# A change to a kernel

A Trainium2 kernel in raw Bass. Each change is traced through the code before it is run; then its result is given, and at the end why.

## The inputs

From the reference program:

~~~python
kernel_name = 'mk_vit_tower_d4_tok_img1024_r4_1d1927'
~~~

The reference program's inputs, by name, type and shape:

~~~text
x: float32 [16, 3, 96, 96]
L0_tok_cls_token: float32 [1, 1, 256]
L0_tok_cls_pos_embedding: float32 [1, 1, 256]
L0_tok_ln1_g: float32 [768]
L0_tok_ln1_b: float32 [768]
L0_tok_W: float32 [768, 256]
L0_tok_bias: float32 [256]
L0_tok_ln2_g: float32 [256]
L0_tok_ln2_b: float32 [256]
L0_attn_Wq: float32 [256, 256]
L0_attn_bq: float32 [256]
L0_attn_Wk: float32 [256, 256]
L0_attn_bk: float32 [256]
L0_attn_Wv: float32 [256, 256]
L0_attn_bv: float32 [256]
L0_attn_Wo: float32 [256, 256]
L0_attn_bo: float32 [256]
L0_attn_Weq: float32 [256, 256]
L0_attn_beq: float32 [256]
L0_attn_Wek: float32 [256, 256]
L0_attn_bek: float32 [256]
L0_attn_amp_w: float32 [16, 256]
L0_attn_amp_b: float32 [16]
L0_attn_ph_w: float32 [16, 256]
L0_attn_ph_b: float32 [16]
L0_attn_mix_w: float32 [16, 16, 16]
L0_attn_mix_b: float32 [16, 16]
L0_attn_ln_g: float32 [256]
L0_attn_ln_b: float32 [256]
L0_ffn_router_weight: float32 [16, 256]
L0_ffn_router_bias: float32 [16]
L0_ffn_gate_up_proj: float32 [16, 256, 512]
L0_ffn_gate_up_bias: float32 [16, 512]
L0_ffn_down_proj: float32 [16, 256, 256]
L0_ffn_down_bias: float32 [16, 256]
L1_attn_wq: float32 [2, 256, 128]
L1_attn_wk: float32 [2, 256, 128]
L1_attn_wv: float32 [2, 256, 128]
L1_attn_wo: float32 [2, 128, 256]
L1_ffn_Wr: float32 [256, 8]
L1_ffn_W1: float32 [8, 256, 352]
L1_ffn_W2: float32 [8, 256, 352]
L1_ffn_W3: float32 [8, 352, 256]
L2_attn_Wq: float32 [256, 256]
L2_attn_bq: float32 [256]
L2_attn_Wk: float32 [256, 256]
L2_attn_bk: float32 [256]
L2_attn_Wv: float32 [256, 256]
L2_attn_bv: float32 [256]
L2_attn_Wo: float32 [256, 256]
L2_attn_bo: float32 [256]
L2_ffn_w_ln1: float32 [256]
L2_ffn_w_ln2: float32 [256]
L2_ffn_W_kvd: float32 [256, 64]
L2_ffn_W_qd: float32 [256, 64]
L2_ffn_W_ku: float32 [64, 128]
L2_ffn_W_qu: float32 [64, 128]
L2_ffn_W_vu: float32 [64, 256]
L2_ffn_W_ropeq: float32 [64, 128]
L2_ffn_W_ropek: float32 [256, 128]
L2_ffn_W_o: float32 [256, 256]
L2_ffn_Wg_s: float32 [256, 256]
L2_ffn_Wu_s: float32 [256, 256]
L2_ffn_Wd_s: float32 [256, 256]
L2_ffn_Wg_r: float32 [7, 256, 256]
L2_ffn_Wu_r: float32 [7, 256, 256]
L2_ffn_Wd_r: float32 [7, 256, 256]
L2_ffn_W_router: float32 [256, 7]
L2_ffn_routing_bias: float32 [7]
L3_attn_in_proj_weight: float32 [768, 256]
L3_attn_in_proj_bias: float32 [768]
L3_attn_out_proj_weight: float32 [256, 256]
L3_attn_out_proj_bias: float32 [256]
L3_ffn_router_w: float32 [8, 256]
L3_ffn_w1: float32 [8, 256, 1024]
L3_ffn_w2: float32 [8, 1024, 256]
~~~

## The kernel

This version passes the check below. Parts that the changes do not touch are left out, as marked.

~~~python
from contextlib import ExitStack
import numpy as np
import concourse.bass as bass
from concourse import mybir
F32 = mybir.dt.float32
F32R = mybir.dt.float32r
U32 = mybir.dt.uint32
ALU = mybir.AluOpType
ACT = mybir.ActivationFunctionType
AX = mybir.AxisListType
P = 128
IMAGES, SEQ, D = 16, 37, 256
# ... lines 13 to 20 left out
KT = D // P
# ... lines 22 to 30 left out
L1_E, L1_HID, L1_PAD = 8, 352, 384
L2_E = 8
L3_E, L3_FF, L3_TOP = 8, 1024, 2
CHUNK = TOKENS * L3_TOP // L3_E
# ... lines 35 to 42 left out
WEIGHTS = {
# ... lines 44 to 46 left out
    "l1": [(n, KT * D) for n in ("l1_q", "l1_k", "l1_v", "l1_o")] + [("l1_router", KT * L1_E)],
    "l2": [(n, KT * D) for n in ("l2_q", "l2_k", "l2_v", "l2_o")],
# ... lines 49 to 54 left out
LATER_AT, LATER_COLS = offsets(WEIGHTS["l2"] + WEIGHTS["mla"])
# ... lines 56 to 63 left out
ROW_AT, ROW_COLS = offsets([
# ... lines 65 to 145 left out
def ordered(eng, sem, start=0):
# ... lines 147 to 169 left out
def build(nc, a, out):
    with ExitStack() as ctx:
        names = set()
        retired = []
        def sb(name, shape, dt=F32, where=ctx):
            return where.enter_context(nc.sbuf_tensor(name, shape, dt))
        def sem(name, where=None):
            assert name not in names
            names.add(name)
            if where is None:
                return ctx.enter_context(nc.semaphore(name))
            retired.append(nc.alloc_semaphore(name))
            return retired[-1]
# ... lines 183 to 189 left out
        row_sb = sb("row_sb", [P, ROW_COLS])
# ... lines 191 to 202 left out
        def row(name, n=None):
            at, width = ROW_AT[name]
            return row_sb[:, at:at + (n or width)]
        def const(name):
            at, width = CONST_AT[name]
            return const_sb[:, at:at + width]
# ... lines 209 to 218 left out
        def group_stats(dve, link, signal, wait, bufs, src, tiles, s_var, rms=False, parts=1):
# ... lines 220 to 341 left out
        def tokens():
            with ExitStack() as st:
# ... lines 344 to 369 left out
                with nc.Block() as block:
                    @block.sync
                    def _(sp):
# ... lines 373 to 379 left out
                        sp.dma_start(row_sb[:, FIRST_ROW:], a["rows"][:, FIRST_ROW:]
# ... lines 381 to 384 left out
                    def _(act):
# ... lines 386 to 390 left out
                        for t in range(TILES):
                            patches(act, t, t % 2 == 1)
                            if t == 2:
                                act.dma_start(rows3[2:3, :], a["rows"][:, ROW_AT["tok_b"][0]:ROW_AT["tok_b"][0] + D])\
                                    .then_inc(s_tokb, 16)
                                act.dma_start(row_sb[:, 0:FIRST_ROW],
# ... lines 397 to 755 left out
        def project(tag, layer, jobs, v_terms, v_bias=None, v_tm=None, pads=(), between=None, prepare=None, then=None, layers=(), made=True):
# ... lines 757 to 760 left out
            RING = 4
# ... lines 762 to 765 left out
            with ExitStack() as st:
# ... lines 767 to 772 left out
                s_unit, s_v, s_vout, s_vd, s_pads, s_t, s_sum = (
                    sem(f"{tag}_{n}", st) for n in ("unit", "v", "vout", "vd", "pads", "t", "sum"))
# ... lines 775 to 1365 left out
        def tiled_experts(tag, w_in, E, top, widths, router, bias=None, clipped=False, down_b=None,
                          dense=None, source=None, then=None, after=None):
            NT = (TOKENS * top + E * (P - 1)) // P
            RING, ROWS, YS = 4, 4, 3
            S, first = (0, 0) if dense is None else (TILES, 1)
            source = xn if source is None else source
            MT, H = len(widths), sum(widths)
# ... lines 1373 to 1377 left out
            full = [m for m in range(MT) if widths[m] == P]
            parts = [(P, 0, len(full) * P)] + [(widths[m], m * P, (m + 1) * P) for m in range(MT) if widths[m] < P]
            NP = len(parts)
            y_rows = nc.dram_tensor(f"{tag}_y_scratch", [NT * P + top * PADDED, D], F32).ap()
            with ExitStack() as st:
# ... lines 1383 to 1395 left out
                if dense is None:
                    down_w, s_dw, down_ready = sb(f"{tag}_down_w", [P, E, MT * D], where=st), sem(f"{tag}_dw", st), 16
# ... lines 1398 to 1416 left out
                xg_tm = sb(f"{tag}_xg_tm", [P, ROWS, D], where=st)
                xg_fm = sb(f"{tag}_xg_fm", [P, 2, KT, P], where=st)
                gate_sb = sb(f"{tag}_gate_sb", [P, 2, MT * P], where=st)
                hid = sb(f"{tag}_hid", [P, 2, MT * P], where=st)
                y_tm = sb(f"{tag}_y_tm", [P, YS, D], where=st)
# ... lines 1422 to 1425 left out
                up_sb = sb(f"{tag}_up_sb", [P, 2, MT * P], where=st) if clipped else None
# ... lines 1427 to 1439 left out
                s_xt, s_xfm, s_gate, s_up, s_silu, s_hid, s_down, s_ytm, s_add, s_diag, s_sum = (
                    sem(f"{tag}_{n}", st) for n in ("xt", "xfm", "gate", "up", "silu", "hid", "down", "ytm", "add", "diag", "sum"))
# ... lines 1442 to 1445 left out
                s_x = [sem(f"{tag}_x{u}", st) for u in range(ROWS)]
                s_y = [sem(f"{tag}_y{u}", st) for u in range(YS)]
                s_back = [sem(f"{tag}_back{t}", st) for t in range(TILES)]
                vector, gpsimd, tensor, scalar = norm_parts(h, xn, follow=values_of(after, value_terms(f"{after}_v")))
# ... lines 1450 to 1454 left out
                def bring_back(eng, tiles):
                    for u in range(YS):
                        eng.wait_ge(s_y[u], 16 * len(range(u, NT, YS)))
# ... lines 1458 to 1460 left out
                with nc.Block() as block:
                    @block.sync
                    def _(sp):
                        sp.dma_start(x_dram.rearrange("(t p) d -> p t d", p=P), source[:, :, :]).then_inc(s_xd, 16)
                        if dense is None:
                            sp.dma_start(down_w[:, :, :],
                                         a[w_in][:, :, width:width + MT * D].rearrange("e p n -> p e n"))\
                                .then_inc(s_dw, 16)
                        sp.wait_ge(s_expert, 1)
                        for n in range(NT):
                            if n >= RING:
                                if clipped:
                                    sp.wait_ge(s_least, MT * (n - RING + 1))
                                    sp.wait_ge(s_upb, MT * (n - RING + 1))
# ... lines 1475 to 1486 left out
                    def _(pool):
# ... lines 1488 to 1506 left out
                        def gather(n):
                            pool.indirect_dma_start(xg_tm[:, n % ROWS, :], None, x_dram,
                                                    bass.IndirectOffsetOnAxis(ap=rows_u[:, n, 0:1], axis=0))\
                                .then_inc(s_x[n % ROWS], 16)
                        for n in range(ROWS):
                            gather(n)
                        pool.wait_ge(s_to, 1)
                        for n in range(NT + 2):
                            if n + ROWS < NT:
                                pool.wait_ge(s_xt, n + 1)
                                gather(n + ROWS)
                            if n >= 2:
                                e = n - 2
                                pool.wait_ge(s_ytm, S + e + 1)
                                pool.indirect_dma_start(y_rows, bass.IndirectOffsetOnAxis(ap=rows_u[:, e, 1:2], axis=0),
                                                        y_tm[:, e % YS, :], None).then_inc(s_y[e % YS], 16)
# ... lines 1523 to 1525 left out
                    def _(pe):
# ... lines 1527 to 1565 left out
                        def turn(n):
                            pe.wait_ge(s_x[n % ROWS], 16 * (n // ROWS + 1))
                            if n >= 2:
                                pe.wait_ge(s_xfm, x_steps * (n - 1))
                            for k in range(KT):
                                mm = pe.transpose(ps[:, 2 + n % 2, k * P:(k + 1) * P],
                                                  xg_tm[:, n % ROWS, k * P:(k + 1) * P], ident)
# ... lines 1573 to 1585 left out
                        for n in range(S + NT + 1):
# ... lines 1587 to 1589 left out
                            elif r < NT:
# ... lines 1591 to 1593 left out
                                w_n, x_n = ring[:, r % RING, :], xg_fm[:, r % 2, :, :]
                            if r < NT:
                                for which, s_made in ((0, s_gate), (1, s_up)):
                                    if n >= 1:
                                        if clipped:
                                            pe.wait_ge(s_upb if which else s_least, MT * n)
                                        else:
                                            pe.wait_ge(s_hid if which else s_silu, NP * n)
                                    for m in range(MT):
# ... lines 1603 to 1616 left out
                            if n >= 1:
# ... lines 1618 to 1621 left out
                                for m in range(MT):
# ... lines 1623 to 1627 left out
                                    mm = pe.matmul(ps[:, 4 + e % 2, 0:D], hid[0:widths[m], e % 2, m * P:(m + 1) * P],
                                                   own, start=(m == 0), stop=(m == MT - 1))
# ... lines 1630 to 1646 left out
                    def _(act):
# ... lines 1648 to 1661 left out
                        def copy_x(n):
# ... lines 1663 to 1665 left out
                            if dense is None:
                                act.activation(xg_fm[:, n % 2, :, :].rearrange("p k r -> p (k r)"),
                                               ps[:, 2 + n % 2, 0:KT * P], ACT.Copy).then_inc(s_xfm, 1)
                                return
                            for k in range(KT):
                                act.activation(xg_fm[:, n % 2, k, :], ps[:, 2 + n % 2, k * P:(k + 1) * P], ACT.Copy,
# ... lines 1672 to 1674 left out
                        for n in range(S + NT + 1):
# ... lines 1676 to 1678 left out
                            if n < NT and clipped:
                                act.wait_ge(s_least, MT * (n + 1))
# ... lines 1681 to 1685 left out
                                for m in range(MT):
                                    c = bias_at + MT + m
# ... lines 1688 to 1700 left out
                            if n >= 1:
# ... lines 1702 to 1705 left out
                                else:
                                    slot, turn = (e - S) % YS, (e - S) // YS
# ... lines 1708 to 1716 left out
                    def _(dve):
# ... lines 1718 to 1754 left out
                        def hidden(n):
# ... lines 1756 to 1759 left out
                            for rows, c0, c1 in parts:
                                dve.tensor_tensor(hid[0:rows, n % 2, c0:c1], ps[0:rows, 1, c0:c1],
# ... lines 1762 to 1880 left out
                        for n in range(NT):
                            if clipped:
# ... lines 1883 to 1885 left out
                                for m in range(MT):
# ... lines 1887 to 1890 left out
                                dve.wait_ge(s_upb, MT * (n + 1))
# ... lines 1892 to 1897 left out
                                dve.scalar_tensor_tensor(out=hid[:, n % 2, :], in0=up_sb[:, n % 2, :], scalar=1.0,
# ... lines 1899 to 1933 left out
        def column_experts(tag, held, w_in, E, top, H, R, gu_by, dn_by, after, ahead=()):
            G = P // R
            NS = -(-((TOKENS * top + E * (R - 1)) // R) // G)
            NT = NS * G
            ROWS, YS = 4, 3
            MT = -(-H // P)
            GU = 2 * KT * H
            CE = E + E % 2
            ROUND = float(3 * 2 ** 22)
            steps = -(-TOKENS // R)
            w_all, s_all, all_ready = held
            y_rows = nc.dram_tensor(f"{tag}_y_scratch", [NS * P + top * PADDED, D], F32).ap()
            with ExitStack() as st:
                lg = sb(f"{tag}_lg", [P, TILES, E], where=st)
                red = sb(f"{tag}_red", [P, TILES], where=st)
                probs = sb(f"{tag}_probs", [P, TILES, E], where=st)
                tables = sb(f"{tag}_tables", [P, 2, P], F32R, where=st)
                chosen = sb(f"{tag}_chosen", [P, TILES + 1, CE], F32R, where=st)
                pick = sb(f"{tag}_pick", [P, top, TILES, E], where=st)
                picked = sb(f"{tag}_picked", [P, top, TILES, E], where=st)
                over = sb(f"{tag}_over", [P, E, steps], where=st)
                upto = sb(f"{tag}_upto", [P, E, E], where=st)
                count, ends, starts = (sb(f"{tag}_{n}", [P, E], where=st) for n in ("count", "ends", "starts"))
                past = sb(f"{tag}_past", [NT, E], where=st)
                number = sb(f"{tag}_number", [NT, 1], where=st)
                tile_e = sb(f"{tag}_tile_e", [NT, 1], U32, where=st)
                at_e = sb(f"{tag}_at_e", [P, TILES, E], where=st)
                at = sb(f"{tag}_at", [P, top * TILES], where=st)
                nearest = sb(f"{tag}_nearest", [P, top * TILES], where=st)
                slot_of = sb(f"{tag}_slot_of", [P, top * TILES], where=st)
                row_of = sb(f"{tag}_row_of", [P, top * TILES], where=st)
                hits = sb(f"{tag}_hits", [P, top, TILES, P], F32R, where=st)
                room = w_sb[:, FIRST_COLS:FIRST_COLS + top * TILES * P]
                diag = room.rearrange("p (n r) -> p n r", r=P)
                in_slot = sb(f"{tag}_in_slot", [P, top * TILES, NS], where=st)
                marks = sb(f"{tag}_marks", [P, top * TILES, 2, NS], F32R, where=st)
                sums = sb(f"{tag}_sums", [P, 2, NS], where=st)
                spare = sb(f"{tag}_spare", [P, NS], where=st)
                to_row = sb(f"{tag}_to_row", [P, NS], where=st)
                rows_u = sb(f"{tag}_rows_u", [P, NS, 2], U32, where=st)
# ... lines 1974 to 1984 stand in the diff
                (s_chain, s_raw, s_exp, s_tables, s_zero, s_pad, s_chosen, s_cnt, s_expert, s_in, s_marks,
                 s_hits, s_sums, s_rows, s_to, s_xd) = (
                    sem(f"{tag}_r{n}", st) for n in ("chain", "raw", "exp", "tables", "zero", "pad", "chosen", "cnt",
                                                     "expert", "in", "marks", "hits", "sums", "rows", "to", "xd"))
                s_xt, s_xfm, s_gate, s_up, s_silu, s_hid, s_ht, s_hfm, s_down, s_ytm, s_diag, s_sum = (
                    sem(f"{tag}_{n}", st) for n in ("xt", "xfm", "gate", "up", "silu", "hid", "ht", "hfm", "down", "ytm",
                                                    "diag", "sum"))
                s_gu = [None] + [sem(f"{tag}_gu{c}", st) for c in range(1, G)]
                s_dn = [None] + [sem(f"{tag}_dn{c}", st) for c in range(1, G)]
                s_x = [sem(f"{tag}_x{u}", st) for u in range(ROWS)]
                s_y = [sem(f"{tag}_y{u}", st) for u in range(YS)]
                s_back = [sem(f"{tag}_back{t}", st) for t in range(TILES)]
                vector, gpsimd, tensor, scalar = norm_parts(h, xn, follow=values_of(after, value_terms(f"{after}_v")))
                real = [P if t < TILES - 1 else LAST for t in range(TILES)]
                pairs = [(i, t) for i in range(top) for t in range(TILES)]
                unit = {"dve": 1, "act": 1, "pool": 1, "sp": 16}
                mine = {who: ([c + 1 for c, w in enumerate(gu_by) if w == who],
                              [c + 1 for c, w in enumerate(dn_by) if w == who]) for who in unit}
                def gate_at(n):
                    return ps[:, 2 * (n % 2), 0:H]
                def up_at(n):
                    return ps[:, 2 * (n % 2) + 1, 0:H]
                def held_by(eng, n, c):
                    return eng.value_load(tile_e[n * G + c:n * G + c + 1, 0:1], min_val=0, max_val=E - 1)
                def whole(e, c0, c1):
                    return w_all[:, bass.ds(e, 1), c0:c1].rearrange("p e n -> p (e n)")
                def bring_back(eng, tiles):
                    for u in range(YS):
                        eng.wait_ge(s_y[u], 16 * len(range(u, NS, YS)))
                    src = y_rows[NS * P:, :].rearrange("(i t p) d -> p i t d", i=top, p=P)
                    for t in tiles:
                        eng.dma_start(back[0:real[t], :, t, :], src[0:real[t], :, t, :]).then_inc(s_back[t], 16)
                with nc.Block() as block:
                    @block.sync
                    def _(sp):
                        sp.dma_start(x_dram.rearrange("(t p) d -> p t d", p=P), xn[:, :, :]).then_inc(s_xd, 16)
                        for name in ahead:
                            load(sp, name)
                        sp.wait_ge(s_expert, 1)
                        for n in range(NS if mine["sp"][0] else 0):
                            if n >= 2:
                                sp.wait_ge(s_up, n - 1)
                            for c in mine["sp"][0]:
                                e = held_by(sp, n, c)
                                sp.dma_start(own_gu[:, c - 1, n % 2, :],
                                             a[w_in][bass.ds(e, 1), :, 0:GU].rearrange("e p n -> p (e n)"))\
                                    .then_inc(s_gu[c], 16)
                        bring_back(sp, range(0, TILES, 2))
                    @block.gpsimd
                    def _(pool):
                        pool.memset(chosen[:, TILES, :].bitcast(F32), 0.0).then_inc(s_zero, 1)
                        if MT * P > H:
                            pool.memset(hid[:, :, H:], 0.0).then_inc(s_pad, 1)
                        pool.wait_ge(s_in, 1)
                        tokens_4 = spread(const("token_no").rearrange("p (t i) -> p t i", i=2)[:, :, 0],
                                          "p (a t o) -> p a t o", [P, top, TILES, NS], a=1, o=1)
                        marks_5 = marks[:, :, :, :].rearrange("p (i t) c n -> p i t c n", i=top)
                        in_4 = in_slot[:, :, :].rearrange("p (i t) n -> p i t n", i=top)
                        pool.tensor_tensor(marks_5[:, :, :, 0, :], in_4, tokens_4, ALU.mult).then_inc(s_marks, 1)
                        pool.wait_ge(s_xd, 16)
                        pool.wait_ge(s_rows, 1)
                        def gather(n):
                            pool.indirect_dma_start(xg_tm[:, n % ROWS, :], None, x_dram,
                                                    bass.IndirectOffsetOnAxis(ap=rows_u[:, n, 0:1], axis=0))\
                                .then_inc(s_x[n % ROWS], 16)
                        for n in range(ROWS):
                            gather(n)
                        pool.wait_ge(s_to, 1)
                        for n in range(NS + 2):
                            if n + ROWS < NS:
                                pool.wait_ge(s_xt, n + 1)
                                gather(n + ROWS)
                            if n >= 2:
                                e = n - 2
                                pool.wait_ge(s_ytm, e + 1)
                                pool.indirect_dma_start(y_rows, bass.IndirectOffsetOnAxis(ap=rows_u[:, e, 1:2], axis=0),
                                                        y_tm[:, e % YS, :], None).then_inc(s_y[e % YS], 16)
                        pool.drain()
                        gpsimd(pool)
                    @block.tensor
                    def _(pe):
                        def count_chosen():
                            pe.wait_ge(s_tables, 2)
                            pe.wait_ge(s_zero, 1)
                            pe.wait_ge(s_chosen, 1)
                            flat = chosen[:, :, :].rearrange("p t e -> p (t e)")
                            wide = (TILES + 1) * CE
                            pe.matmul(ps[:, 6, 0:wide], tables[:, 0, :], flat, start=True, stop=False)
                            for j in range(1, TILES + 1):
                                mm = pe.matmul(ps[:, 6, j * CE:wide], tables[:, 1, :], flat[:, 0:wide - j * CE],
                                               start=False, stop=(j == TILES))
                            mm.then_inc(s_cnt, 1)
                        def list_rows():
                            pe.wait_ge(s_marks, 1 + top)
                            for j, (i, t) in enumerate(pairs):
                                pe.wait_ge(s_hits, i + 1)
                                mm = pe.matmul(ps[:, 7, 0:2 * NS], hits[0:real[t], i, t, :],
                                               marks[0:real[t], j, :, :].rearrange("p c n -> p (c n)"),
                                               start=(j == 0), stop=(j == len(pairs) - 1))
                            mm.then_inc(s_sums, 1)
                        def turn(n):
                            pe.wait_ge(s_x[n % ROWS], 16 * (n // ROWS + 1))
                            for k in range(KT):
                                mm = pe.transpose(ps[:, 4, (n % 2) * D + k * P:(n % 2) * D + (k + 1) * P],
                                                  xg_tm[:, n % ROWS, k * P:(k + 1) * P], ident)
                            mm.then_inc(s_xt, 1)
                        stay_awake(pe, 12)
                        count_chosen()
                        stay_awake(pe, 16)
                        list_rows()
                        stay_awake(pe, 10)
                        turn(0)
                        pe.wait_ge(s_expert, 1)
                        pe.wait_ge(s_all, all_ready)
                        whose = []
                        for n in range(NS + 2):
                            if n < NS:
                                whose.append(held_by(pe, n, 0))
                                pe.wait_ge(s_xfm, n + 1)
                                for c in range(1, G):
                                    pe.wait_ge(s_gu[c], unit[gu_by[c - 1]] * (n + 1))
                                for which, to, s_made, s_free in ((0, gate_at(n), s_gate, s_silu), (1, up_at(n), s_up, s_hid)):
                                    if n >= 2:
                                        pe.wait_ge(s_free, n - 1)
                                    for k in range(KT):
                                        c0 = (which * KT + k) * H
                                        for c in range(G):
                                            mm = pe.matmul(to[c * R:(c + 1) * R, :], xg_fm[:, n % 2, k, c * R:(c + 1) * R],
                                                           own_gu[:, c - 1, n % 2, c0:c0 + H] if c
                                                           else whole(whose[n], c0, c0 + H),
                                                           start=(k == 0), stop=(k == KT - 1))
                                    mm.then_inc(s_made, 1)
                            if 0 <= n - 1 < NS:
                                e = n - 1
                                pe.wait_ge(s_hid, e + 1)
                                if e >= 1:
                                    pe.wait_ge(s_hfm, e)
                                elif MT * P > H:
                                    pe.wait_ge(s_pad, 1)
                                for m in range(MT):
                                    mm = pe.transpose(ps[:, 5, m * P:(m + 1) * P], hid[:, e % 2, m * P:(m + 1) * P], ident)
                                mm.then_inc(s_ht, 1)
                            if n + 1 < NS:
                                turn(n + 1)
                            if n >= 2:
                                e = n - 2
                                pe.wait_ge(s_hfm, e + 1)
                                for c in range(1, G):
                                    pe.wait_ge(s_dn[c], unit[dn_by[c - 1]] * (e + 1))
                                if e >= 2:
                                    pe.wait_ge(s_ytm, e - 1)
                                for m in range(MT):
                                    for c in range(G):
                                        mm = pe.matmul(ps[c * R:(c + 1) * R, 6 + e % 2, 0:D],
                                                       hid_fm[:, e % 2, m * P + c * R:m * P + (c + 1) * R],
                                                       own_dn[:, c - 1, e % 2, m * D:(m + 1) * D] if c
                                                       else whole(whose[e], GU + m * D, GU + (m + 1) * D),
                                                       start=(m == 0), stop=(m == MT - 1))
                                mm.then_inc(s_down, 1)
                        stay_awake(pe, 28)
                        pe.wait_ge(s_ytm, NS)
                        pe.wait_ge(s_diag, len(pairs))
                        for t in range(TILES):
                            pe.wait_ge(s_back[t], 16)
# ... lines 2149 to 2156 left out
                    def _(act):
# ... lines 2158 to 2167 left out
                        def copy_x(n):
# ... lines 2169 to 2171 left out
                            act.activation(xg_fm[:, n % 2, :, :].rearrange("p k r -> p (k r)"),
# ... lines 2173 to 2177 left out
                        for n in range(NS + 2):
# ... lines 2179 to 2183 left out
                            if 0 <= n - 1 < NS:
# ... lines 2185 to 2188 left out
                                act.activation(hid_fm[:, e % 2, :], ps[:, 5, 0:MT * P], ACT.Copy).then_inc(s_hfm, 1)
                            if n + 1 < NS:
                                copy_x(n + 1)
                            if n >= 2:
                                e = n - 2
                                act.wait_ge(s_down, e + 1)
                                if e >= YS:
                                    act.wait_ge(s_y[e % YS], 16 * (e // YS))
                                act.activation(y_tm[:, e % YS, :], ps[:, 6 + e % 2, 0:D], ACT.Copy).then_inc(s_ytm, 1)
                            for c in (mine["act"][1] if n < NS else ()):
                                whose = held_by(act, n, c)
                                act.activation(own_dn[:, c - 1, n % 2, :], whole(whose, GU, GU + MT * D), ACT.Copy)\
# ... lines 2201 to 2204 left out
                    def _(dve):
# ... lines 2206 to 2233 left out
                        signal(dve.tensor_reduce(number[:, :], past[:, :], AX.X, ALU.add))
                        link(dve.scalar_tensor_tensor(out=at_e[:, :, :],
                                                      in0=spread(starts[:, :], "p (o e) -> p o e", [P, TILES, E], o=1),
                                                      scalar=float(R), in1=before, op0=ALU.mult, op1=ALU.add))
                        dve.tensor_scalar(tile_e[:, :], number[:, :], float(E - 1), None, ALU.min).then_inc(s_expert, 1)
                        link(dve.tensor_tensor(picked[:, :, :, :], pick[:, :, :, :],
                                               spread(at_e[:, :, :], "p (a t) e -> p a t e", [P, top, TILES, E], a=1),
                                               ALU.mult))
                        link(dve.tensor_reduce(at[:, :].rearrange("p (i t) -> p i t", i=top), picked[:, :, :, :], AX.X,
                                               ALU.add))
                        link(dve.tensor_scalar(nearest[:, :], at[:, :], 1.0 / P, 0.5 - 0.5 / P, ALU.mult, ALU.subtract))
                        link(dve.tensor_scalar(nearest[:, :], nearest[:, :], ROUND, None, ALU.add))
                        link(dve.tensor_scalar(slot_of[:, :], nearest[:, :], ROUND, None, ALU.subtract))
                        shape = [P, top * TILES, NS]
                        dve.tensor_tensor(in_slot[:, :, :], spread(slot_of[:, :], "p (n o) -> p n o", shape, o=1),
                                          spread(const("tile_no")[:, 0:NS], "p (a n) -> p a n", shape, a=1),
                                          ALU.is_equal).then_inc(s_in, 1)
                        link(dve.scalar_tensor_tensor(out=row_of[:, :], in0=slot_of[:, :], scalar=-float(P),
                                                      in1=at[:, :], op0=ALU.mult, op1=ALU.add))
                        shape = [P, TILES, P]
                        for i in range(top):
                            own = row_of[:, i * TILES:(i + 1) * TILES]
                            dve.tensor_tensor(hits[:, i, :, :],
                                              spread(const("within")[:, 0:P], "p (a r) -> p a r", shape, a=1),
                                              spread(own, "p (t o) -> p t o", shape, o=1), ALU.is_equal)\
                                .then_inc(s_hits, 1)
                        link(dve.tensor_reduce(red[:, :], score, AX.X, ALU.max))
                        link(dve.tensor_tensor(probs[:, :, :], score, red3, ALU.subtract))
                        dve.sem_inc(s_raw, 1)
                        dve.wait_ge(s_sums, 1)
                        sums_ps = ps[:, 7, 0:2 * NS].rearrange("p (c n) -> p c n", c=2)
                        dve.tensor_copy(rows_u[:, :, 0], sums_ps[:, 0, :]).then_inc(s_rows, 1)
                        link(dve.tensor_copy(sums[:, :, :], sums_ps))
                        signal(dve.scalar_tensor_tensor(out=to_row[:, :], in0=sums[:, 1, :], scalar=0.0,
                                                        in1=spare[:, :], op0=ALU.is_equal, op1=ALU.mult))
                        link(dve.scalar_tensor_tensor(out=sums[:, 0, :], in0=sums[:, 1, :], scalar=float(PADDED),
                                                      in1=sums[:, 0, :], op0=ALU.mult, op1=ALU.add))
                        dve.scalar_tensor_tensor(out=rows_u[:, :, 1], in0=sums[:, 0, :], scalar=float(NS * P - PADDED),
                                                 in1=to_row[:, :], op0=ALU.add, op1=ALU.add).then_inc(s_to, 1)
                        experts = {}
                        def copy_gu(n):
                            for c in mine["dve"][0]:
                                experts[n, c] = held_by(dve, n, c)
                                dve.tensor_copy(own_gu[:, c - 1, n % 2, :], whole(experts[n, c], 0, GU)).then_inc(s_gu[c], 1)
                        def copy_dn(n):
                            for c in mine["dve"][1]:
                                if n >= 2:
                                    dve.wait_ge(s_down, n - 1)
                                whose = experts[n, c] if (n, c) in experts else held_by(dve, n, c)
                                dve.tensor_copy(own_dn[:, c - 1, n % 2, :], whole(whose, GU, GU + MT * D))\
                                    .then_inc(s_dn[c], 1)
                        dve.wait_ge(s_expert, 1)
                        dve.wait_ge(s_all, all_ready)
                        copy_gu(0)
                        copy_gu(1)
                        dve.wait_ge(s_exp, 1)
                        link(dve.tensor_reduce(red[:, :], probs[:, :, :], AX.X, ALU.add))
                        link(dve.reciprocal(red[:, :], red[:, :]))
                        link(dve.tensor_tensor(probs[:, :, :], probs[:, :, :], red3, ALU.mult))
                        link(dve.tensor_tensor(picked[:, :, :, :], pick[:, :, :, :],
                                               spread(probs[:, :, :], "p (a t) e -> p a t e", [P, top, TILES, E], a=1),
                                               ALU.mult))
                        link(dve.tensor_reduce(share[:, :, :], picked[:, :, :, :], AX.X, ALU.add))
                        for n in range(NS):
                            dve.wait_ge(s_up, n + 1)
                            dve.wait_ge(s_silu, n + 1)
                            if n >= 2:
                                dve.wait_ge(s_ht, n - 1)
                            dve.tensor_tensor(hid[:, n % 2, 0:H], up_at(n), gate_sb[:, n % 2, :], ALU.mult).then_inc(s_hid, 1)
                            if n + 2 < NS:
                                copy_gu(n + 2)
                            copy_dn(n)
                            if n < len(pairs):
                                dve.tensor_scalar(diag[:, n, :], ident, share[:, n // TILES, n % TILES:n % TILES + 1], None,
                                                  ALU.mult).then_inc(s_diag, 1)
                        def ready(dve, g):
                            dve.wait_ge(s_sum, g + 1)
                            for t in range(*GROUPS[g]):
                                x = h[0:real[t], t, :]
                                signal(dve.tensor_tensor(x, ps[0:real[t], 4 + t // 2, (t % 2) * D:(t % 2 + 1) * D], x,
                                                         ALU.add))
                            wait()
                        vector(dve, ready)
        def chunked_experts():
            E, top = L3_E, L3_TOP
            RING, ROWS = 4, 4
            ROUND = float(3 * 2 ** 22)
            base = list(fetched)
            width = KT * L3_FF + L3_FF // P * D
            MT = L3_FF // P
# ... lines 2324 to 2328 left out
            with ExitStack() as st:
# ... lines 2330 to 2350 left out
                xp_tm = sb("l3_xp_tm", [HCH, ROWS, 2, D], where=st)
                xp_fm = sb("l3_xp_fm", [P, 2, KT, CHUNK], where=st)
                hid = sb("l3_hid", [P, 2, MT, CHUNK], where=st)
# ... lines 2354 to 2360 left out
                s_x = [sem(f"l3c_x{u}", st) for u in range(ROWS)]
                s_y = [sem(f"l3c_y{u}", st) for u in range(2)]
                s_xt, s_xfm, s_up, s_hid, s_down, s_yfm, s_yt, s_ytm = (
                    sem(f"l3c_{n}", st) for n in ("xt", "xfm", "up", "hid", "down", "yfm", "yt", "ytm"))
# ... lines 2365 to 2381 left out
                with nc.Block() as block:
# ... lines 2383 to 2395 left out
                    def _(pe):
# ... lines 2397 to 2418 left out
                        for n in range(E + 2):
                            if 1 <= n <= E:
# ... lines 2421 to 2424 left out
                                for j in range(MT // 2):
# ... lines 2426 to 2434 left out
                            if n < E:
                                pe.wait_ge(s_x[n % ROWS], 32 * (n // ROWS + 1))
                                if n >= 1:
                                    pe.wait_ge(s_xfm, n)
                                for k in range(KT):
                                    for q in (1, 0):
                                        c = k * CHUNK + HALVES[q]
                                        mm = pe.transpose(ps[:, 0, c:c + HCH], xp_tm[:, n % ROWS, q, k * P:(k + 1) * P],
# ... lines 2443 to 2454 left out
                            if 1 <= n <= E:
                                e = n - 1
                                w = w_slot(e)[0]
                                for m in range(KT):
                                    if e >= 1:
                                        pe.wait_ge(s_yfm, 2 * (e - 1) + m + 1)
                                    for k in range(MT):
# ... lines 2462 to 2464 left out
                                        mm = pe.matmul(ps[:, 5 + m, 0:CHUNK], w[:, at_w:at_w + P],
                                                       hid[:, e % 2, k, :], start=(k == 0), stop=(k == MT - 1))
# ... lines 2467 to 2476 left out
                    def _(act):
# ... lines 2478 to 2482 left out
                        for e in range(E):
                            for j in range(MT // 2):
# ... lines 2485 to 2487 left out
                                act.activation(hid[:, e % 2, 2 * j:2 * j + 2, :].rearrange("p i c -> p (i c)"),
# ... lines 2489 to 2587 left out
                    def _(pool):
# ... lines 2589 to 2599 left out
                        def bring(n):
                            for q in range(2):
                                if n == 0:
                                    pool.wait_ge(s_rows, q + 1)
                                pool.indirect_dma_start(
                                    xp_tm[:, n % ROWS, q, :], None, x_dram,
                                    bass.IndirectOffsetOnAxis(ap=rows_u[:, 0, q, n:n + 1], axis=0))\
                                    .then_inc(s_x[n % ROWS], 16)
                        for n in range(ROWS):
                            bring(n)
                        pool.wait_ge(s_to, 2)
                        for n in range(E + 2):
                            if n + ROWS < E:
                                pool.wait_ge(s_xt, n + 1)
                                bring(n + ROWS)
# ... lines 2615 to 2629 left out
            sp.dma_start(down_l2[0], a["l2_experts"][1:, :, down_at:l0_width].rearrange("e p n -> p e n"))\
                .then_inc(s_w[1], 16)
        def fetch_l3(sp):
            for u in range(2):
                fetch(sp, "l3_experts", l3_width, u, u)
        tokens()
        with ExitStack() as st:
            q_fm, eq_fm, ek_fm = (sb(f"l0_{n}", [P, KT, Q_COLS], where=st) for n in ("q_fm", "eq_fm", "ek_fm"))
            k_fm = sb("l0_k_fm", [P, KT, PADDED], where=st)
            placed = placed_values("l0a", st)
            with ExitStack() as st2:
                v_fm = sb("l0_v_fm", [P, KT, PADDED], where=st2)
                v_tm = sb("l0_v_tm", [P, TILES, D], where=st2)
                mixing = mix_values(st2, v_fm, v_tm)
                project("l0p", "l0", plain("l0_v", v_fm, "l0_bv") + plain("l0_q", q_fm, "l0_bq")
                        + plain("l0_k", k_fm, "l0_bk") + plain("l0_eq", eq_fm, "l0_beq")
                        + plain("l0_ek", ek_fm, "l0_bek"), value_terms("l0_v"), row("l0_bv"), v_tm,
                        pads=(q_fm[:, :, TOKENS:], eq_fm[:, :, TOKENS:], ek_fm[:, :, TOKENS:], v_fm[:, :, TOKENS:]), between=mixing,
                        prepare=placed[3])
            ctx_fm = sb("l0_ctx_fm", [P, KT, PADDED], where=st)
            attend("l0a", placed, range(HEADS), ctx_fm, q_fm, k_fm, eq_fm, ek_fm, mask=const("decay"), scale=0.25)
            project_out("l0o", ctx_fm, "l0_o", row("l0_bo"), xn, (h, xn, False, None, logits_of(weight("l0_router"))), affine=(row("l0_ln_g"), row("l0_ln_b")))
        at = WEIGHT_AT["l0_down_b"][0]
        tiled_experts("l0e", "l0_experts", L0_E, L0_TOP, (P, P), weight("l0_router"), row("l0_rb"), clipped=True,
                      down_b=w_sb[0:L0_E, at:at + D], after="l1")
        recycle()
        with ExitStack() as st1:
            l1_w = sb("l1_w", [P, L1_E, 2 * KT * L1_HID + L1_PAD // P * D], where=st1)
            s_l1w = sem("l1_w", st1)
            def bring_l1(sp):
                by_image(sp, v_img, 1, (s_vimg,), ((0, IMAGES),))
                sp.dma_start(l1_w[:, :, :], a["l1_experts"].rearrange("e p n -> p e n")).then_inc(s_l1w, 16)
            with ExitStack() as st:
                q_fm, k_fm, ctx_fm = (sb(f"l1_{n}", [P, KT, PADDED], where=st) for n in ("q_fm", "k_fm", "ctx_fm"))
                jobs = []
                for w, dst in (("l1_q", q_fm), ("l1_k", k_fm)):
                    for terms, _, d, _, _, _ in plain(w, dst):
                        jobs.append((terms, "swap", d, None, const("cos1"), const("sin1")))
                v_img, s_vimg = sb("l1_v_img", [P, IMAGES, D], where=st), sem("l1_vimg", st)
                project("l1p", "l1", jobs, value_terms("l1_v"), pads=(q_fm[:, :, TOKENS:], ctx_fm[:, :, TOKENS:]),
# ... lines 2670 to 2676 stand in the diff
        st0 = ExitStack()
        x0n = sb("mla_x0n", [P, TILES, D], where=st0)
        with ExitStack() as st:
            q_fm = sb("l2_q_fm", [P, KT, Q_COLS], where=st)
            k_fm, ctx_fm = (sb(f"l2_{n}", [P, KT, PADDED], where=st) for n in ("k_fm", "ctx_fm"))
            placed = placed_values("l2a", st)
            project("l2p", "l2", plain("l2_q", q_fm, "l2_bq") + plain("l2_k", k_fm, "l2_bk"), value_terms("l2_v"),
                    row("l2_bv"), pads=(q_fm[:, :, TOKENS:],), prepare=placed[3],
                    then=lambda sp: placed[4](sp, range(6)), layers=("l3",))
            attend("l2a", placed, range(6, HEADS), ctx_fm, q_fm, k_fm, mask=const("sparse"), mask_op=ALU.mult, scale=0.25,
                   then=fetch_l2)
            project_out("l2o", ctx_fm, "l2_o", row("l2_bo"), h, (xn, x0n, True, "w_ln1", latents_of(weight("mla_lat"))), to=xn)
        with ExitStack() as st:
            lat = sb("mla_lat_fm", [P, PADDED], where=st)
            q_fm = sb("mla_q_fm", [P, KT, Q_COLS], where=st)
            k_fm, ctx_fm = (sb(f"mla_{n}", [P, KT, PADDED], where=st) for n in ("k_fm", "ctx_fm"))
            placed = placed_values("mlaa", st)
            latents("mlal", lat)
            one = {n: weight(f"mla_{n}", 1)[:, 0, :] for n in ("q", "qrot", "k_lat", "v")}
            jobs = []
            for m in range(KT):
                f = slice(m * P, (m + 1) * P)
                jobs.append(([(one["q"][:, f], lat)], [(one["qrot"][:, f], lat)], q_fm[:, m, :], None,
                             const("cos2"), const("sin2")))
                jobs.append(([(one["k_lat"][:, f], lat)] + [(weight("mla_k")[:, k, f], x_fm[:, k, :]) for k in range(KT)],
                             [(weight("mla_krot")[:, k, f], x_fm[:, k, :]) for k in range(KT)], k_fm[:, m, :], None,
                             const("cos2"), const("sin2")))
            project("mlap", "mla", jobs, [(one["v"], lat)], pads=(q_fm[:, :, TOKENS:],), prepare=placed[3], made=False,
                    then=lambda sp: placed[4](sp, range(HPT)))
            attend("mlaa", placed, range(HPT, HEADS), ctx_fm, q_fm, k_fm, mask=const("causal"), mask_op=ALU.add, scale=0.25)
            project_out("mlao", ctx_fm, "mla_o", None, xn, (xn, x0n, True, "w_ln2", logits_of(weight("mla_router"))))
        tiled_experts("l2e", "l2_experts", L2_E - 1, 2, (P, P), weight("mla_router"), row("mla_rb", L2_E - 1),
                      dense=(dense_w[0], s_w[0], 16, down_l2[0], s_w[1], 16, xn, "w_ln2"), source=x0n, then=fetch_l3, after="l3")
        fetched[0] += 1
        fetched[1] += 1
        st0.close()
        recycle()
        with ExitStack() as st:
            q_fm = sb("l3_q_fm", [P, KT, Q_COLS], where=st)
# ... lines 2716 to 2733 left out
def layout(i):
# ... lines 2735 to 2806 left out
    def experts(*parts):
# ... lines 2808 to 2811 left out
    pad_in = ((0, 0), (0, L1_PAD - L1_HID), (0, 0))
    def with_shared(shared, routed):
        return np.concatenate([i[f"L2_ffn_{shared}"][None], i[f"L2_ffn_{routed}"]], 0)
    return {
# ... lines 2816 to 2820 left out
        "l0_experts": np.concatenate([
            experts(gu[:, :, :D], gu[:, :, D:]),
            i["L0_ffn_gate_up_bias"].reshape(L0_E, L0_BIASES, P).transpose(0, 2, 1),
            experts(i["L0_ffn_down_proj"])], 2),
        "l1_experts": experts(i["L1_ffn_W2"], i["L1_ffn_W1"], np.pad(i["L1_ffn_W3"], pad_in)),
        "l2_experts": experts(with_shared("Wg_s", "Wg_r"), with_shared("Wu_s", "Wu_r"), with_shared("Wd_s", "Wd_r")),
        "l3_experts": experts(i["L3_ffn_w1"], i["L3_ffn_w2"]),
# ... lines 2828 to 2840 left out
~~~

## The check

Each version is built for the chip and then run in the instruction-level simulator with its race detector on. The run must end, and the outputs must be finite and agree with the reference within bounds. A version can fail by a data race, a semaphore race, a deadlock, NaN or inf, wrong values, a read of memory that it has not written, or a refusal by the build. The simulator fills memory that was never written with NaN and refuses most reads of bytes that still belong to an earlier tile.

## Change 1, to the kernel above

~~~diff
--- before.py
+++ after.py
@@ -1974,11 +1974,11 @@
                 share = sb(f"{tag}_share", [P, top, TILES], where=st)
                 own_gu = sb(f"{tag}_own_gu", [P, G - 1, 2, GU], where=st)
                 own_dn = sb(f"{tag}_own_dn", [P, G - 1, 2, MT * D], where=st)
-                xg_tm = sb(f"{tag}_xg_tm", [P, ROWS, D], where=st)
-                xg_fm = sb(f"{tag}_xg_fm", [P, 2, KT, P], where=st)
+                xg_tm = row_sb[:, YS * D:(YS + ROWS) * D].rearrange("p (u d) -> p u d", d=D)
+                xg_fm = const("pe")[:, 0:2 * KT * P].rearrange("p (u k r) -> p u k r", u=2, k=KT)
                 gate_sb = sb(f"{tag}_gate_sb", [P, 2, H], where=st)
-                hid = sb(f"{tag}_hid", [P, 2, MT * P], where=st)
-                hid_fm = sb(f"{tag}_hid_fm", [P, 2, MT * P], where=st)
+                hid = const("pe")[:, 2 * KT * P:2 * (KT + MT) * P].rearrange("p (u r) -> p u r", u=2)
+                hid_fm = row_sb[:, (YS + ROWS) * D:(YS + ROWS) * D + 2 * MT * P].rearrange("p (u r) -> p u r", u=2)
                 y_tm = row_sb[:, 0:YS * D].rearrange("p (u d) -> p u d", d=D)
                 back = w_all.rearrange("p e n -> p (e n)")[:, 0:top * TILES * D]\
                     .rearrange("p (i t d) -> p i t d", i=top, t=TILES)
@@ -2670,7 +2670,7 @@
                         then=bring_l1)
                 attend_wide((v_img, s_vimg), ctx_fm, q_fm, k_fm, 1.0 / P)
                 project_out("l1o", ctx_fm, "l1_o", None, h, (h, xn, False, None, logits_of(weight("l1_router"))))
-            column_experts("l1e", (l1_w, s_l1w, 16), "l1_experts", L1_E, 2, L1_HID, 64, ('dve',), ('dve',), after="l2",
+            column_experts("l1e", (l1_w, s_l1w, 16), "l1_experts", L1_E, 2, L1_HID, 32, ('dve', 'dve', 'sp'), ('dve', 'dve', 'act'), after="l2",
                            ahead=("l2", "mla"))
         recycle()
         hold_expert_w()
~~~

### Trace

1. Hunk one replaces four private tiles by views: `xg_tm` onto `row_sb` after `y_tm`, `xg_fm` and `hid` onto `const("pe")`, and `hid_fm` onto `row_sb` after `xg_tm`. Hunk two sets R from 64 to 32, so G goes from 2 to 4. Gate/up copies go to ('dve','dve','sp') and down copies to ('dve','dve','act'). This touches NS, `tile_e`, `own_gu`, `own_dn`, `s_gu[1..3]`, `s_dn[1..3]` and the quadrants of banks 0-3, 6 and 7.

2. Sizes of the views. D=256, KT=2, MT=ceil(352/128)=3. In `row_sb`: `y_tm` 0:768, `xg_tm` 768:1792, `hid_fm` 1792:2560. In `pe`: `xg_fm` 0:512, `hid` 512:1280. The views are mutually disjoint. If `pe` holds TILES*D = 5*256 = 1280 columns, the fit is exact; its width and its readers are left out.

3. Does anyone later read the overwritten rows? `row("l2_bv")` and `row("l2_bo")` are read after this phase. The order in `ROW_AT` is left out, so neither safety nor loss is shown.

4. First writes through the views. `pool.memset(hid[:, :, H:], 0.0)` pads columns 352:384 of both slots, and `dve.tensor_tensor(hid[:, n % 2, 0:H]` fills the rest. `xg_tm` is filled by the gather and awaited on `s_x[n % ROWS]`; `xg_fm` and `hid_fm` are filled by ScalarE copies, awaited on `s_xfm` and `s_hfm`. Each is written under its new name before the read.

5. Counts. (1184 + 8*31)//32 = 44, NS = 11, NT = 44, steps = 19. `past` and `tile_e` take 44 partitions, within 128. NS falls from 13, so `tile_no` and `rows_u` need fewer columns.

6. Space: `own_gu` is 3*2*1408*4 = 33792 B, up 22528. `own_dn` is 18432 B, up 12288. The views release 4096+4096+3072+3072 = 14336 B. Net growth is about 20 KiB; the total cannot be formed from the printed lines.

7. PSUM: outputs start at partitions 0, 32, 64, 96 with 32 rows each, 352 columns within a bank. Does one `start` clear a neighbour's bits? The Trainium skill's PSUM page gives the zero region as bank by quadrant, so each c has its own quadrant.

8. DVE copies, c=1,2. `copy_gu(n + 2)` follows `dve.wait_ge(s_up, n + 1)`, freeing slot n%2; `copy_dn(n)` waits `s_down >= n-1`. At n=2 that is 1, so down tile 0 is over. These close.

9. ScalarE copy, c=3. At trip n it runs after `act.wait_ge(s_down, e + 1)` with e=n-2, which is n-1, so slot n%2 is free. At n=0 and 1 both slots are fresh. Its initial waits for `s_expert` and the weights are in left-out lines.

10. SP copies, c=3: is slot reuse guarded? `if n >= 2: sp.wait_ge(s_up, n - 1)`: at n=2 it wants 1, and up tile 0 has finished reading slot 0. At n=10 it wants 9, tile 8 done. The write-after-read side is sound.

11. Is arrival of the right transfer proven? SP issues n=0 into slot 0 and n=1 into slot 1 with nothing between but a register load. Both do `.then_inc(s_gu[c], 16)` on the single `s_gu[3]`. TensorE at n=0 waits `unit["sp"] * 1` = 16. Each DMA raises the semaphore in portions as its engines finish, so for example 10 from DMA 0 and 6 from DMA 1 meet 16 while part of slot 0 is absent. The Trainium skill's DMA page describes exactly this and asks for one semaphore per in-flight slot, and adds that DMAs of one issuing engine do not complete in order.

12. Does a later wait close it? DMA 2 waits for `s_up` 1, reached after the wait for 16, yet DMA 1 may still be open. TensorE's wait for 32 can then mix DMA 1 and DMA 2. Nine further pairs behave alike. Neighbouring streams split their semaphores: `s_x[n % ROWS]`, `s_y[e % YS]`, `s_back[t]`. `s_gu` is split only by c; with 'dve' alone it had in-order unit increments, so this path is newly live.

13. Tail: `bring_back` waits for all `s_y` (u=0: 4 transfers, u=1: 4, u=2: 3, total 11), after every down product, so `back` over `w_all` is safe. No cyclic wait appears: SP's n=0,1 transfers need only `s_expert`.

14. Ranking: the shared DMA semaphore of step 11 exists on every run, because two transfers are outstanding at the first wait. Row aliasing and space remain unproven. The expected first report is a semaphore race on `l1e_gu3`.

Verdict before the run: it fails with a semaphore race (chance of passing: 17 in 100).

### Result

The version failed with a semaphore race.

~~~text
SemaphoreRace: PE (I-13488) waits for semaphore $179 l1e_gu3 >= 16, which can be met by SP (I-5464) (incremented it to 16) and also by SP (I-5478) (incremented it to 32): on hardware the wait may pass after either.
~~~

## Trying a fix

Step 11 found this fault. The message's SP (I-5464) and SP (I-5478) are the loads of tiles 0 and 1, both counted on $179 `l1e_gu3`, and PE (I-13488) is tile 0's wait for 16. Each slot of `own_gu` that SP loads gets its own count, for step 12's later pairs too.

~~~diff
--- before.py
+++ after.py
@@ -2001,4 +2001,5 @@
                 mine = {who: ([c + 1 for c, w in enumerate(gu_by) if w == who],
                               [c + 1 for c, w in enumerate(dn_by) if w == who]) for who in unit}
+                sp_gu = {c: (s_gu[c], sem(f"{tag}_gu{c}_odd", st)) for c in mine["sp"][0]}
                 def gate_at(n):
                     return ps[:, 2 * (n % 2), 0:H]
@@ -2029,5 +2030,5 @@
                                 sp.dma_start(own_gu[:, c - 1, n % 2, :],
                                              a[w_in][bass.ds(e, 1), :, 0:GU].rearrange("e p n -> p (e n)"))\
-                                    .then_inc(s_gu[c], 16)
+                                    .then_inc(sp_gu[c][n % 2], 16)
                         bring_back(sp, range(0, TILES, 2))
                     @block.gpsimd
@@ -2103,5 +2104,8 @@
                                 pe.wait_ge(s_xfm, n + 1)
                                 for c in range(1, G):
-                                    pe.wait_ge(s_gu[c], unit[gu_by[c - 1]] * (n + 1))
+                                    if c in sp_gu:
+                                        pe.wait_ge(sp_gu[c][n % 2], 16 * (n // 2 + 1))
+                                    else:
+                                        pe.wait_ge(s_gu[c], unit[gu_by[c - 1]] * (n + 1))
                                 for which, to, s_made, s_free in ((0, gate_at(n), s_gate, s_silu), (1, up_at(n), s_up, s_hid)):
                                     if n >= 2:
~~~

Load n+2 raises the same semaphore as load n, but SP issues it only after `s_up` reaches n+1, which follows TensorE's wait for load n. Each count is therefore unambiguous. Even tiles end at 96 and odd tiles at 80. One more semaphore is needed, and the build got past allocation with the others. The row aliasing of step 3 and waits in left-out ScalarE lines remain the main risks. Chance of passing: 76 in 100.

The patched version passed the check.

The run confirms that the split count closes the reported race and that the views, the space and R=32 stand in this check; the patched version was not run on a chip. It cures the fault without a new wait between transfers, so both can still be in flight. It costs one semaphore and keeps all of the change. The warning about ScalarE's waits rested on left-out lines. The printed lines show no second place to mend.

## Why change 1 failed

The deciding rule is that, where a wait counts a DMA's increments, an increment which it does not count must be ordered after the wait, or after the increments that it counts. Load 1's increments to `l1e_gu3` are ordered after neither TensorE's wait for 16 nor load 0's increments. The Trainium skill's DMA page supports it: engines finish independently, and each in-flight slot needs its own semaphore. Before the change, `('dve',)` fed `s_gu` with unit increments from one in-order queue.

On a chip, partial increments of both transfers could reach the count while slot 0 holds incomplete weights, giving matmuls stale data (not run).

The trace in hindsight. The forecast was right, and steps 11 and 12 decided it. Step 6 miscounts the released space: `xg_fm` is 2 * 2 * 128 floats, 2048 B and not 4096, so the four views release 12288 B and not 14336, and the growth from these tiles is 22528 B (22 KiB), not about 20 KiB. Step 12's count is loose: there are ten adjacent pairs in all, so eight remain beyond the two that steps 11 and 12 name. Neither slip touches the verdict. Steps 2, 3, 6 and 9 leaned on left-out lines: the width of `pe`, the order of `ROW_AT`, the space total and ScalarE's opening waits. The patched version keeps the same views and R=32 and passed, so those doubts are settled for the check, though not for a chip.

To carry over. When a copy that fed a double-buffered tile moves from a compute engine to a DMA queue, check at each wait which other transfers can already raise the same semaphore. Each of them that the wait does not count must be ordered after the wait or after the increments that it counts; where transfers must stay in flight together, one semaphore per slot gives this if a slot's next transfer follows the wait for its last one.
